# A change to a kernel

A Trainium2 kernel in Tile for eight cores. Each change is traced through the code before it is run; then its result is given, and at the end why.

## The inputs

From the reference program:

~~~python
kernel_name = 'mk_sandwich_d1_jaxref_r4_9863d5'
~~~

The reference program's inputs, by name, type and shape, before any split over the cores:

~~~text
L0_attn_hidden_states: bfloat16 [2, 2048, 1024]
L0_attn_w_qkv: bfloat16 [1536, 1024]
L0_attn_b_qkv: bfloat16 [1536]
L0_attn_w_dense: bfloat16 [1024, 1024]
L0_attn_b_dense: bfloat16 [1024]
L0_ffn_W_base: bfloat16 [1024, 1024]
L0_ffn_b_base: bfloat16 [1024]
L0_ffn_W_router: bfloat16 [8, 1024]
L0_ffn_A: bfloat16 [8, 16, 1024]
L0_ffn_B: bfloat16 [8, 1024, 16]
~~~

## The kernel

This version passes the check below. Parts that the changes do not touch are left out, as marked.

~~~python
import functools
import numpy as np
import ml_dtypes
from concourse import mybir
import concourse.bass as bass
from concourse.masks import make_identity
ACT = mybir.ActivationFunctionType
ALU = mybir.AluOpType
F32 = mybir.dt.float32
BF = mybir.dt.bfloat16
ALL8 = ("core_a", "core_b", "hbm")
EPS = 1e-5
SM_SCALE = 1.0 / 32.0
PACE = 0.46
SAFE_LO, SAFE_HI = 1e-25, 1e25
def input_shard_spec():
    return {
        "L0_attn_hidden_states": ("core_a", None, None),
        "L0_attn_w_qkv": (None, ALL8),
        "L0_attn_w_dense": (None, ("core_a", "core_b")),
        "L0_ffn_W_base": (None, ALL8),
        "L0_ffn_W_router": (None, ALL8),
        "L0_ffn_A": (None, None, ALL8),
        "L0_ffn_B": (None, ALL8, None),
    }
def _rope_table():
    inv = (1.0 / 1000000.0 ** (np.arange(0, 32, 2, dtype=np.float32) / 32)).astype(np.float32)
    d = np.arange(128) % 32
    tab = np.zeros((4, 128, 2, 512), np.float32)
    for c in range(4):
        tok = ((4 * np.arange(8)[:, None] + c) * 64 + np.arange(64)[None, :]).reshape(-1).astype(np.float32)
        ang = (tok[None, :] * inv[d % 16][:, None]).astype(np.float32)
        tab[c, :, 0] = np.cos(ang)
        tab[c, :, 1] = np.where(d < 16, -1.0, 1.0)[:, None] * np.sin(ang)
    return tab.astype(ml_dtypes.bfloat16)
def _consts():
    t = np.zeros((128, 320), np.float32)
    for k in range(128):
        t[k, k] = 1.0
        t[k, 128 + (k ^ 16)] = 1.0
        t[k, 256 + k % 64 + 1 : 320] = -1e30
    return t.astype(ml_dtypes.bfloat16)
def _select():
    t = np.zeros((16, 8, 128), np.float32)
    for g in range(8):
        t[g, g] = 1.0
        t[8 + g, g] = 1.0
    return t.astype(ml_dtypes.bfloat16)
def kernel(tc, ins, outs):
    nc = tc.nc
    x_in = ins["L0_attn_hidden_states"]
    w_qkv, b_qkv = ins["L0_attn_w_qkv"], ins["L0_attn_b_qkv"]
    w_dense, b_dense = ins["L0_attn_w_dense"], ins["L0_attn_b_dense"]
    W_base, b_base = ins["L0_ffn_W_base"], ins["L0_ffn_b_base"]
    W_router, A_in, B_in = ins["L0_ffn_W_router"], ins["L0_ffn_A"], ins["L0_ffn_B"]
    out = outs[0]
    G = [list(range(8))]
    pid_sp = nc.sync.partition_id()
    pid_dv = nc.vector.partition_id()
    rope_dram = nc.inline_tensor(_rope_table(), name="rope_tab")
    const_dram = nc.inline_tensor(_consts(), name="const_tab")
    sel_dram = nc.inline_tensor(_select(), name="sel_tab")
    c_sp = nc.sync.snap(pid_sp % 4)
    c_dv = nc.vector.snap(pid_dv % 4)
    b4_sp = nc.sync.snap(pid_sp // 4 * 4)
    b4_dv = nc.vector.snap(pid_dv // 4 * 4)
    VG = nc.dram_tensor("vgather", [8, 9, 64, 264], BF)
    OB = [nc.dram_tensor("ogather%d" % t, [8, 128, 1024], BF) for t in range(4)]
    with (
        tc.tile_pool(name="const", bufs=1) as cst,
        tc.tile_pool(name="wts", bufs=1) as wts,
        tc.tile_pool(name="work", bufs=2) as wk,
        tc.tile_pool(name="pp", bufs=4) as ppool,
        tc.tile_pool(name="small", bufs=3) as sm,
        tc.tile_pool(name="psS", bufs=2, space=bass.MemoryType.PSUM) as psS,
        tc.tile_pool(name="psV", bufs=2, space=bass.MemoryType.PSUM) as psV,
        tc.tile_pool(name="psO", bufs=2, space=bass.MemoryType.PSUM) as psO,
    ):
        WKV = wts.tile([128, 8, 512], BF, name="WKV")
        WQ = wts.tile([128, 8, 1024], BF, name="WQ")
        WD = wts.tile([128, 8, 1024], BF, name="WD")
        WF = wts.tile([128, 8, 1288], BF, name="WF")
        KG = wts.tile([128, 72, 2, 64], BF, name="KG")
        KGv = KG[:].rearrange("p (r b) h k -> p r b (h k)", r=8)
        FL = wts.tile([128, 8, 16], BF, name="FL")
        shared = [WKV[:], WQ[:], WD[:], WF[:], KG[:], FL[:], VG[:]] + [o[:] for o in OB]
        with tc.collective(replica_groups=G, shared_outs=shared, sems=18) as cc:
            sems = list(cc.sems)
            def bcast(dst, src, pattern, acq):
                s = sems.pop(0)
                inc = cc.remote_dma_broadcast_einops(dst, src, remote_sem=s, repeat=pattern)
                cc.wait_inc(s, inc, acquire=[acq])
            ctab = cst.tile([128, 320], BF, name="ctab")
            ident, perm, cmask = ctab[:, 0:128], ctab[:, 128:256], ctab[:, 256:320]
            w_nat = wts.tile([96, 16, 128], BF, name="w_nat")
            wv = w_qkv[:, :].rearrange("(k e p) f -> p e k f", k=8, e=2)
            wnv = w_nat[:].rearrange("p (k e) f -> p e k f", e=2)
            nc.scalar.dma_start(out=wnv[:, 1], in_=wv[:, 1])
            nc.scalar.dma_start(out=ctab[:], in_=const_dram[:, :])
            nc.scalar.dma_start(out=wnv[:, 0], in_=wv[:, 0])
            brow = cst.tile([12, 128], BF, name="brow")
            bview = b_qkv[:].rearrange("(h k s d) -> h s k d", h=2, k=4, s=6, d=32)
            for h in range(2):
                nc.scalar.dma_start(
                    out=brow[h * 6 : h * 6 + 6, :].rearrange("o (k d) -> o k d", k=4), in_=bview[h]
                )
            bv = cst.tile([1, 256], BF, name="bv")
            nc.scalar.dma_start(
                out=bv[:].rearrange("o (k d) -> o k d", k=8),
                in_=b_qkv[:].rearrange("(o k s d) -> o s k d", o=1, k=8, s=6)[:, 5],
            )
            xt = wts.tile([128, 4, 1024], BF, name="xt")
            xv = x_in[0].rearrange("(t jj c i) f -> c jj i t f", c=4, i=64, jj=2)
            rope = cst.tile([128, 2, 512], BF, name="rope")
            for lo, hi in ((0, 1), (1, 4)):
                for jj in range(2):
                    nc.sync.dma_start(
                        out=xt[jj * 64 : jj * 64 + 64, lo:hi, :],
                        in_=xv[bass.ds(c_sp, 1), jj, :, lo:hi].rearrange("c i t f -> (c i) t f"),
                    )
                if lo == 0:
                    nc.sync.dma_start(
                        out=rope[:], in_=rope_dram[bass.ds(c_sp, 1)].rearrange("c p s t -> (c p) s t")
                    )
            ones1 = cst.tile([1, 128], BF, name="ones1")
            nc.gpsimd.memset(ones1[:], 1.0)
            onesb = cst.tile([128, 128], BF, name="onesb")
            nc.gpsimd.memset(onesb[:], 1.0)
            mhalf = cst.tile([128, 1], F32, name="mhalf")
            nc.gpsimd.memset(mhalf[:], -0.5)
            iota8 = cst.tile([128, 8], F32, name="iota8")
            for e in range(8):
                nc.gpsimd.memset(iota8[:, e : e + 1], float(e))
            zero = cst.tile([64, 264], BF, name="zero")
            nc.gpsimd.memset(zero[:], 0.0)
            nc.gpsimd.memset(KGv[:, :, 0, :], 0.0)
            nc.scalar.dma_start(out=VG[:, 0, :, :].rearrange("r p f -> p r f"), in_=zero[:].unsqueeze(1).broadcast_to([64, 8, 264]))
            def psum_o(dt_, n):
                t_ = psO.tile([128, 512], F32, tag="o", name="po")
                return t_[:].bitcast(dt_)[:, :n] if dt_ != F32 else t_[:, :n]
            def stage(n):
                return wk.tile([128, 1288], BF, tag="stage", name="stage", bufs=3)[:, :n]
            ptw = [None, None]
            for e in (1, 0):
                ptw[e] = psS.tile([128, 1024], F32, tag="S", name="ptw")[:].bitcast(BF)[:, 0:1024]
                for n in range(8):
                    nc.tensor.transpose(ptw[e][:, n * 96 : n * 96 + 96], w_nat[:, 2 * n + e, :], ident[0:96, 0:96])
            ev, od = (p[:, 0:768].rearrange("p (k s d) -> p s k d", k=8, s=3) for p in ptw)
            mkv = stage(512)
            nc.scalar.copy(out=mkv[:, 0:256].rearrange("p (k d) -> p k d", k=8), in_=od[:, 1])
            nc.scalar.copy(out=mkv[:, 256:512].rearrange("p (k d) -> p k d", k=8), in_=od[:, 2])
            bcast(WKV[:], mkv, "R p c -> S p R c", WKV[:])
            mq = stage(1024)
            mqv = mq.rearrange("p (h b k d) -> p b h k d", h=2, b=4, k=4)
            for s in range(4):
                src = (ev[:, s] if s < 3 else od[:, 0]).rearrange("p (h k) d -> p h k d", h=2)
                nc.scalar.copy(out=mqv[:, (s % 2) * 2 + s // 2], in_=src)
            bcast(WQ[:], mq, "R p c -> S p R c", WQ[:])
            biasT = cst.tile([128, 10], F32, name="biasT")
            pt = psum_o(BF, 1024)
            nc.tensor.transpose(pt[:, 0:12], brow[:], ident[0:12, 0:12])
            bsrc = pt[:, 0:12].rearrange("p (h s) -> p h s", h=2)
            for h in range(2):
                nc.vector.tensor_copy(
                    out=biasT[:, 4 * h : 4 * h + 4].rearrange("p (q e) -> p q e", q=2),
                    in_=bsrc[:, h, 0:4].rearrange("p (e q) -> p q e", e=2),
                )
            nc.vector.tensor_copy(out=biasT[:, 8:10], in_=bsrc[:, :, 4])
            def rstd_of(mv):
                r = sm.tile([128, 1], F32, tag="rstd", name="rstd")
                ve = sm.tile([128, 1], F32, tag="ve", name="ve")
                nc.gpsimd.tensor_scalar(out=ve[:], in0=mv[:, 1:2], scalar1=EPS, scalar2=None, op0=ALU.add)
                nc.gpsimd.tensor_tensor(out=r[:], in0=ve[:], in1=mhalf[:], op=ALU.pow)
                return r
            def normed(dst, src):
                st = sm.tile([128, 2, 6], F32, tag="st", name="st")
                mv = sm.tile([128, 2], F32, tag="mv", name="mv")
                for i in range(2):
                    nc.vector.bn_stats(out=st[:, i, :], in_=src[:, i * 512 : i * 512 + 512])
                nc.vector.bn_aggr(out=mv[:], in_=st[:].rearrange("p a b -> p (a b)"))
                r = rstd_of(mv)
                nc.vector.tensor_scalar(
                    out=dst, in0=src, scalar1=mv[:, 0:1], scalar2=r[:], op0=ALU.subtract, op1=ALU.mult
                )
            def transposed(dst, src):
                pt = psum_o(BF, 1024)
                for k in range(8):
                    nc.tensor.transpose(pt[:, k * 128 : k * 128 + 128], src[:, k * 128 : k * 128 + 128], ident)
                nc.vector.tensor_copy(out=dst.rearrange("p k c -> p (k c)"), in_=pt)
            def rope_apply(dst3, ps, bias_cols, nblk, t):
                n = nblk * 128
                qb = wk.tile([128, 512], BF, tag="qb", name="qb")
                nc.vector.tensor_tensor(
                    out=qb[:, :n].rearrange("p (b t) -> p b t", b=nblk),
                    in0=ps.rearrange("p (b t) -> p b t", b=nblk),
                    in1=bias_cols.unsqueeze(2).broadcast_to([128, nblk, 128]),
                    op=ALU.add,
                )
                rot = psum_o(F32, n)
                nc.tensor.matmul(rot, lhsT=perm, rhs=qb[:, :n], start=True, stop=True)
                t1 = wk.tile([128, 512], BF, tag="t1", name="t1")
                t2 = wk.tile([128, 512], BF, tag="t2", name="t2")
                cos = rope[:, 0, t * 128 : t * 128 + 128].unsqueeze(1).broadcast_to([128, nblk, 128])
                sin = rope[:, 1, t * 128 : t * 128 + 128].unsqueeze(1).broadcast_to([128, nblk, 128])
                v3 = lambda a: a[:, :n].rearrange("p (b t) -> p b t", b=nblk)
                nc.vector.tensor_tensor(out=v3(t1), in0=v3(qb), in1=cos, op=ALU.mult)
                nc.vector.tensor_tensor(out=v3(t2), in0=rot.rearrange("p (b t) -> p b t", b=nblk), in1=sin, op=ALU.mult)
                nc.vector.tensor_tensor(
                    out=dst3,
                    in0=t1[:, :n].rearrange("p (b j q) -> p b j q", b=nblk, j=2),
                    in1=t2[:, :n].rearrange("p (b j q) -> p b j q", b=nblk, j=2),
                    op=ALU.add,
                )
            VGf = VG[:, :, :, :].rearrange("r b p f -> (r b) p f")
            src_dv, src_sp = [], []
            for r in range(4):
                for eng, c, b4, dst in ((nc.vector, c_dv, b4_dv, src_dv), (nc.sync, c_sp, b4_sp, src_sp)):
                    if r == 0:
                        dst.append(eng.snap((b4 + c) * 9 + 1))
                    else:
                        dst.append(eng.snap((b4 + (c + r) % 4) * 9 + (c + r) // 4))
            is3 = nc.sync.snap((c_sp + 1) // 4)
            row3 = nc.sync.snap((b4_sp + 3) * 9)
            xnT, Kd, Vd = [], {}, {}
            KX = wts.tile([128, 2, 2, 64], BF, name="KX")
            VX56 = wts.tile([128, 264], BF, name="VX56")
            VX7 = wts.tile([128, 264], BF, name="VX7")
            def norm_x(t):
                xn = wk.tile([128, 1024], BF, tag="xn", name="xn")
                normed(xn[:], xt[:, t, :])
                xT = wts.tile([128, 8, 128], BF, name="xnT%d" % t)
                transposed(xT[:], xn[:])
                xnT.append(xT)
            def piece(t):
                xT = xnT[t]
                kvps = psum_o(F32, 512)
                kps, vps = kvps[:, 0:256], kvps[:, 256:512]
                for h in range(2):
                    for k in range(8):
                        nc.tensor.matmul(
                            kps[:, h * 128 : h * 128 + 128],
                            lhsT=WKV[:, k, h * 128 : h * 128 + 128],
                            rhs=xT[:, k, :],
                            start=(k == 0),
                            stop=(k == 7),
                        )
                    yield 0.44
                for k in range(8):
                    nc.tensor.matmul(vps, lhsT=xT[:, k, :], rhs=WKV[:, k, 256:512], start=(k == 0), stop=False)
                    if k == 3:
                        yield 0.44
                nc.tensor.matmul(vps, lhsT=ones1[:], rhs=bv[:], start=False, stop=True)
                yield 0.6
                kown = wk.tile([128, 2, 2, 64], BF, tag="kown", name="kown")
                rope_apply(kown[:].rearrange("p j h q -> p h j q"), kps, biasT[:, 8:10], 2, t)
                vown = wk.tile([128, 8, 33], BF, tag="vown", name="vown")
                nc.gpsimd.memset(vown[:, :, 32:33], 1.0)
                nc.vector.tensor_copy(out=vown[:, :, 0:32], in_=vps.rearrange("p (k d) -> p k d", k=8))
                kdst = KGv[:, :, 1 + 2 * t : 3 + 2 * t, :].rearrange("p r b f -> p r (b f)")
                bcast(kdst, kown[:].rearrange("p j h q -> p (j h q)"), "R p f -> S p R f", kdst)
                vdst = VG[:, 1 + 2 * t : 3 + 2 * t, :, :].rearrange("r b p f -> r (b p) f")
                bcast(vdst, vown[:].rearrange("p k d -> p (k d)"), "R p f -> S R p f", vdst)
                kd = wts.tile([128, 2, 2, 4, 64], BF, name="Kd%d" % t)
                vd = wts.tile([128, 2, 2, 264], BF, name="Vd%d" % t)
                for r in range(4):
                    nc.vector.tensor_copy(out=kd[:, :, :, r, :], in_=KG[:, bass.ds(src_dv[r] + 2 * t, 2)])
                    nc.sync.dma_start(
                        out=vd[(r % 2) * 64 : (r % 2) * 64 + 64, :, r // 2, :],
                        in_=VGf[bass.ds(src_sp[r] + 2 * t, 2)].rearrange("b p f -> p b f"),
                    )
                for i in range(2):
                    Kd[2 * t + i] = kd[:, i]
                    Vd[2 * t + i] = vd[:, i]
                if t < 2:
                    nc.vector.tensor_copy(
                        out=KX[:, :, t, :],
                        in_=KG[:, bass.ds((b4_dv + 3) * 9 + 2 + 2 * t, 1)].rearrange("p b h k -> p (b h) k"),
                    )
                todo = (
                    ((VX56[0:64], row3 + is3 * 2), (VX56[64:128], row3 + 2), (VX7[0:64], row3 + 2)),
                    ((VX7[64:128], row3 + is3 * 4),),
                )
                for dst, off in todo[t] if t < 2 else ():
                    nc.sync.dma_start(out=dst, in_=VGf[bass.ds(off, 1)].rearrange("b p f -> (b p) f"))
            bd_b = cst.tile([128, 1024], BF, name="bd_b")
            bb_b = cst.tile([128, 1024], BF, name="bb_b")
            def tail_weights():
                wd_nat = wts.tile([128, 8, 2, 64], BF, name="wd_nat")
                h2_sp = nc.sync.snap(pid_sp % 2)
                wdv = w_dense[:, :].rearrange("(n p) (k h d) -> h p n k d", p=128, k=2, h=2)
                for k in range(2):
                    nc.sync.dma_start(
                        out=wd_nat[:, :, k, :], in_=wdv[bass.ds(h2_sp, 1), :, :, k].rearrange("h p n d -> (h p) n d")
                    )
                wb_nat = wts.tile([128, 8, 128], BF, name="wb_nat")
                nc.sync.dma_start(out=wb_nat[:], in_=W_base[:, :].rearrange("(n p) d -> p n d", p=128))
                a_nat = wts.tile([128, 128], BF, name="a_nat")
                nc.sync.dma_start(out=a_nat[:], in_=A_in[:, :, :].rearrange("e r d -> (e r) d"))
                r_nat = wts.tile([8, 128], BF, name="r_nat")
                nc.sync.dma_start(out=r_nat[:], in_=W_router[:, :])
                bb_nat = wts.tile([128, 8, 16], BF, name="bb_nat")
                nc.sync.dma_start(out=bb_nat[:], in_=B_in[:, :, :].rearrange("e o r -> o e r"))
                nc.sync.dma_start(out=bd_b[:], in_=b_dense[:].rearrange("(o f) -> o f", o=1).broadcast_to([128, 1024]))
                nc.sync.dma_start(out=bb_b[:], in_=b_base[:].rearrange("(o f) -> o f", o=1).broadcast_to([128, 1024]))
                md = stage(1024)
                pt = psum_o(BF, 1024)
                for n in range(8):
                    nc.tensor.transpose(
                        pt[:, n * 128 : n * 128 + 128], wd_nat[:, n].rearrange("p k d -> p (k d)"), ident
                    )
                nc.vector.tensor_copy(out=md, in_=pt)
                yield 0.5
                bcast(WD[:], md, "R p f -> S p R f", WD[:])
                mf = stage(1288)
                pt = psum_o(BF, 1024)
                for n in range(8):
                    nc.tensor.transpose(pt[:, n * 128 : n * 128 + 128], wb_nat[:, n], ident)
                nc.vector.tensor_copy(out=mf[:, 0:1024], in_=pt)
                yield 0.5
                pt = psum_o(BF, 1024)
                nc.tensor.transpose(pt[:, 0:128], a_nat[:], ident)
                nc.tensor.transpose(pt[:, 128:136], r_nat[:], ident[0:8, 0:8])
                nc.tensor.transpose(pt[:, 136:264], bb_nat[:].rearrange("p e r -> p (e r)"), ident)
                nc.vector.tensor_copy(out=mf[:, 1024:1288], in_=pt[:, 0:264])
                yield 0.2
                bcast(WF[:], mf, "R p f -> S p R f", WF[:])
            QT = [wts.tile([128, 2, 2, 4, 64], BF, name="QT%d" % t) for t in range(4)]
            def project_q(t):
                for h in range(2):
                    qps = psO.tile([128, 512], F32, tag="o", name="po")
                    for blk in range(4):
                        for k in range(8):
                            nc.tensor.matmul(
                                qps[:, blk * 128 : blk * 128 + 128],
                                lhsT=WQ[:, k, (h * 4 + blk) * 128 : (h * 4 + blk) * 128 + 128],
                                rhs=xnT[t][:, k, :],
                                start=(k == 0),
                                stop=(k == 7),
                            )
                        yield 0.44
                    rope_apply(
                        QT[t][:, :, h].rearrange("p j b q -> p b j q"), qps[:], biasT[:, 4 * h : 4 * h + 4], 4, t
                    )
            PX = [wts.tile([128, 1024], BF, name="PX%d" % u) for u in range(2)]
            REC = wts.tile([128, 16, 8], F32, name="REC")
            ctxT = {}
            def attention(slots, maxima=None):
                todo = []
                step = 0
                def flush(upto):
                    while todo and todo[0][0] <= upto:
                        todo.pop(0)[1]()
                for j in slots:
                    t, jj = j // 2, j % 2
                    if jj == 0:
                        ctxT[t] = wk.tile([128, 8, 128], BF, tag="ctxT", name="ctxT", bufs=4)
                    yield ("slot", j)
                    mrow = maxima(j) if maxima is not None else None
                    for u in range(2):
                        tiles = [(j, 0), (j, 1)] + [(i, a) for i in range(max(0, j - 3), j) for a in range(2)]
                        if j == 5 or j == 7:
                            tiles.append("x")
                        if j == 6:
                            tiles.append("x6")
                        grp = Group(j, u, len(tiles))
                        diag = None
                        for n, tl in enumerate(tiles):
                            if tl == "x6" and mrow is None:
                                part = (PX[u][64:128], VX56[64:128])
                            else:
                                part = scores(j, u, tl, mrow)
                                step += 1
                            last = n == len(tiles) - 1
                            if n == 0:
                                diag = part
                            else:
                                todo.append((step + 2, functools.partial(grp.weigh, *part)))
                            if last:
                                todo.append((step + 2, functools.partial(grp.weigh, *diag)))
                                todo.append((step + 2, grp.normalise))
                                todo.append((step + 3, grp.transpose))
                            flush(step)
                            yield None
                flush(step + 9)
            def scores(j, u, tl, mrow):
                t, jj = j // 2, j % 2
                q = QT[t]
                S = psS.tile([128, 1024], F32, tag="S", name="S")
# ... lines 389 to 394 left out
                for h in range(2):
                    for bk in range(2):
# ... lines 397 to 400 left out
                        if tl == "x" and j == 5 or tl == "x6":
                            mine = slice(64, 128) if tl == "x6" else slice(0, 64)
                            nc.tensor.matmul(o[mine], lhsT=KX[rows, h, 0, :], rhs=rhs, start=True, stop=last)
                            if mrow is None:
                                rhs6 = QT[3][rows, 0, h].rearrange("p b q -> p (b q)")
                                nc.tensor.matmul(o[64:128], lhsT=KX[rows, h, 0, :], rhs=rhs6, start=True, stop=True)
                        elif tl == "x":
                            nc.tensor.matmul(
                                o, lhsT=KX[rows, h].rearrange("p n k -> p (n k)"), rhs=rhs, start=True, stop=last
                            )
                        else:
                            i, a = tl
                            lk = Kd[i][rows, h, 2 * a : 2 * a + 2, :].rearrange("p r k -> p (r k)")
                            nc.tensor.matmul(o, lhsT=lk, rhs=rhs, start=True, stop=last)
                        if mrow is not None:
                            for p in range(2):
                                g = bk * 4 + h * 2 + p
                                nc.tensor.matmul(
                                    S[krows, g * 128 : g * 128 + 128],
                                    lhsT=SEL[0][:, g, krows],
                                    rhs=mrow[u][:],
                                    start=False,
                                    stop=True,
                                    skip_group_check=True,
                                )
                if mrow is not None:
# ... lines 427 to 429 left out
                if tl == "x" and j == 5 and mrow is None:
                    P = PX[u]
                elif tl == (j, 0):
                    P = ppool.tile([128, 1024], BF, tag="Pd", name="Pd", bufs=2)
                else:
                    P = ppool.tile([128, 1024], BF, tag="P", name="P")
# ... lines 436 to 453 left out
            class Group:
                def __init__(self, j, u, count):
                    self.j, self.u, self.count, self.n = j, u, count, 0
                    self.bank = None
                def weigh(self, P, V):
                    if self.bank is None:
                        self.bank = psV.tile([128, 512], F32, tag="acc", name="acc")
# ... lines 461 to 475 left out
                def normalise(self):
                    rec = REC[:, 2 * self.j + self.u, :].unsqueeze(2)
                    nc.vector.reciprocal(out=rec, in_=self.acc[:, :, 32:33])
                    self.cn = wk.tile([128, 8, 32], BF, tag="cn", name="cn")
                    nc.vector.tensor_tensor(
                        out=self.cn[:], in0=self.acc[:, :, 0:32], in1=rec.broadcast_to([128, 8, 32]), op=ALU.mult
                    )
                def transpose(self):
                    t, jj = self.j // 2, self.j % 2
                    pt = self.bank[:, 264:392].bitcast(BF)
                    cf = self.cn[:].rearrange("p g d -> p (g d)")
                    for h in range(2):
                        nc.tensor.transpose(pt[:, h * 128 : h * 128 + 128], cf[:, h * 128 : h * 128 + 128], ident)
                    dst = ctxT[t][:].rearrange("p (h u e) t -> p u h e t", h=2, u=2)[:, self.u]
                    nc.vector.tensor_copy(
                        out=dst[:, :, :, jj * 64 : jj * 64 + 64], in_=pt.rearrange("p (h e q) -> p h e q", h=2, e=2)
                    )
                    done.add((self.j, self.u))
            done, SEL = set(), [None]
            def row_maxima(j):
                t, jj = j // 2, j % 2
                out_ = []
                for u in range(2):
                    mneg = sm.tile([128, 8], F32, tag="mneg", name="mneg")
                    for bk in range(2):
                        rows = slice(32 * (2 * u + bk), 32 * (2 * u + bk) + 32)
                        for h in range(2):
                            for p in range(2):
                                g = bk * 4 + h * 2 + p
                                lq = QT[t][rows, jj, h, 2 * p : 2 * p + 2, :].rearrange("p e q -> p (e q)")
                                S = psS.tile([128, 1024], F32, tag="S", name="S")
# ... lines 507 to 516 left out
                                m2 = sm.tile([128, 2], F32, tag="m2", name="m2")
# ... lines 518 to 531 left out
                    mhl = sm.tile([128, 16], BF, tag="mhl", name="mhl")
# ... lines 533 to 536 left out
                    mT = sm.tile([16, 128], BF, tag="mT", name="mT")
# ... lines 538 to 540 left out
            def post(t, fin, tail=False):
                y = wk.tile([128, 1024], BF, tag="y", name="y")
# ... lines 543 to 553 left out
                yn = wk.tile([128, 1024], BF, tag="yn", name="yn")
                normed(yn[:], y[:])
                x1 = wk.tile([128, 1024], BF, tag="x1", name="x1")
                (nc.vector if tail else nc.gpsimd).tensor_tensor(out=x1[:], in0=yn[:], in1=xt[:, t, :], op=ALU.add)
                xn = wk.tile([128, 1024], BF, tag="xn", name="xn")
                normed(xn[:], x1[:])
                xT = wk.tile([128, 8, 128], BF, tag="x1T", name="x1T")
# ... lines 561 to 568 left out
                lg = sm.tile([128, 8], F32, tag="lg", name="lg")
                nc.vector.tensor_copy(out=lg[:], in_=hp[:, 128:136])
                mx = sm.tile([128, 8], F32, tag="mx", name="mx")
                ix = sm.tile([128, 8], mybir.dt.uint32, tag="ix", name="ix")
                nc.vector.max_with_indices(mx[:], ix[:], lg[:])
                ixf = sm.tile([128, 2], F32, tag="ixf", name="ixf")
                nc.vector.tensor_copy(out=ixf[:], in_=ix[:, 0:2])
                df = sm.tile([128, 1], F32, tag="df", name="df")
                nc.vector.tensor_tensor(out=df[:], in0=mx[:, 1:2], in1=mx[:, 0:1], op=ALU.subtract)
                ee = sm.tile([128, 1], F32, tag="ee", name="ee")
                nc.scalar.activation(out=ee[:], in_=df[:], func=ACT.Exp)
                ep = sm.tile([128, 1], F32, tag="ep", name="ep")
                nc.vector.tensor_scalar(out=ep[:], in0=ee[:], scalar1=1.0, scalar2=0.5, op0=ALU.add, op1=ALU.mult)
                ww = sm.tile([128, 2], F32, tag="ww", name="ww")
                nc.vector.reciprocal(out=ww[:, 0:1], in_=ep[:])
                nc.vector.tensor_tensor(out=ww[:, 1:2], in0=ww[:, 0:1], in1=ee[:], op=ALU.mult)
                g1 = sm.tile([128, 8], F32, tag="g1", name="g1")
                g2 = sm.tile([128, 8], F32, tag="g2", name="g2")
# ... lines 587 to 593 left out
                hw = sm.tile([128, 128], BF, tag="hw", name="hw")
# ... lines 595 to 600 left out
                y2 = wk.tile([128, 1024], BF, tag="y", name="y")
                for n in range(2):
                    ps = psum_o(F32, 512)
                    for k in range(8):
                        nc.tensor.matmul(
                            ps, lhsT=xT[:, k, :], rhs=WF[:, k, n * 512 : n * 512 + 512], start=(k == 0), stop=False
                        )
                        if k % 2:
                            yield 0.44
                    if n == 0:
                        pt = psum_o(BF, 1024)
                        nc.tensor.transpose(pt[:, 0:128], hw[:], ident)
                        hwT = sm.tile([128, 128], BF, tag="hwT", name="hwT")
                        nc.vector.tensor_copy(out=hwT[:], in_=pt[:, 0:128])
                        yield ("gap", 1)
                    nc.tensor.matmul(ps, lhsT=hwT[:], rhs=WF[:, 4 * n : 4 * n + 4, 1160:1288], start=False, stop=True)
                    nc.vector.tensor_tensor(
                        out=y2[:, n * 512 : n * 512 + 512], in0=ps, in1=bb_b[:, n * 512 : n * 512 + 512], op=ALU.add
                    )
                yn = wk.tile([128, 1024], BF, tag="yn", name="yn")
                normed(yn[:], y2[:])
                yield 0.2
                fin.append(wk.tile([128, 1024], BF, tag="fin", name="fin"))
                (nc.vector if tail else nc.gpsimd).tensor_tensor(out=fin[0][:], in0=yn[:], in1=x1[:], op=ALU.add)
            def store(t):
                for b in range(2):
                    ov = out[b].rearrange("(j c i) f -> j c i f", c=4, i=64)
                    for jj in range(2):
                        nc.sync.dma_start(
                            out=ov[2 * t + jj], in_=OB[t][4 * b : 4 * b + 4, jj * 64 : jj * 64 + 64, :]
                        )
            def finish(t, tail=False):
                while not {(2 * t + jj, u) for jj in range(2) for u in range(2)} <= done:
                    yield ("gap", 1)
                fin = []
                yield from post(t, fin, tail)
                bcast(OB[t][:, :, :], fin[0][:], "R p f -> S R p f", OB[t][:, :, :])
                store(t)
            def drain(g):
                for _ in g:
                    pass
            class Thread:
                def __init__(self, *parts):
                    self.parts, self.sleep = list(parts), 0
                def advance(self, keep=0):
                    while len(self.parts) > keep:
                        try:
                            got = next(self.parts[0])
                        except StopIteration:
                            self.parts.pop(0)
                            continue
                        if isinstance(got, tuple):
                            self.sleep = got[1]
                            return None
                        return got
                    return None
            def kv(t):
                norm_x(t)
                yield 0.5
                yield from piece(t)
            order = tc.manual_schedule(engines={mybir.EngineType.PE, mybir.EngineType.Activation})
            order.__enter__()
            drain(kv(0))
            drain(project_q(0))
            drain(kv(1))
            early = Thread(project_q(1), kv(2), project_q(2), kv(3), project_q(3))
            late = Thread(tail_weights(), finish(0), finish(1), finish(2))
            left = {2: 4, 4: 2, 6: 0}
            credit = 0.0
            for got in attention(range(8)):
                if got is not None:
                    if got[1] in left:
                        while len(early.parts) > left[got[1]]:
                            early.sleep = 0
                            early.advance(left[got[1]])
                    continue
                credit = min(credit + PACE, 1.0)
                for th in (early, late):
                    th.sleep -= 1
                for th in (early, late):
                    while credit > 0 and th.sleep <= 0:
                        cost = th.advance()
                        if cost is None:
                            break
                        credit -= cost
            while early.parts or late.parts:
                for th in (early, late):
                    th.advance()
            order.__exit__(None, None, None)
            rr = sm.tile([128, 2], F32, tag="rr", name="rr")
            recf = REC[:].rearrange("p n g -> p (n g)")
            nc.vector.tensor_reduce(out=rr[:, 0:1], in_=recf, axis=mybir.AxisListType.X, op=ALU.min)
            nc.vector.tensor_reduce(out=rr[:, 1:2], in_=recf, axis=mybir.AxisListType.X, op=ALU.max)
            bad = sm.tile([128, 2], BF, tag="bad", name="bad")
            nc.vector.tensor_scalar(
# ... lines 696 to 700 left out
            fps = psum_o(F32, 2)
            nc.tensor.matmul(fps, lhsT=onesb[:], rhs=bad[:], start=True, stop=True)
            fl = sm.tile([128, 16], BF, tag="fl", name="fl")
            nc.gpsimd.memset(fl[:], 0.0)
            nc.vector.tensor_copy(out=fl[:, 0:2], in_=fps)
            bcast(FL[:], fl[:], "R p f -> S p R f", FL[:])
            fsum = sm.tile([128, 1], F32, tag="fsum", name="fsum")
            nc.vector.tensor_reduce(
                out=fsum[:], in_=FL[:].rearrange("p r f -> p (r f)"), axis=mybir.AxisListType.X, op=ALU.add
            )
            flag = sm.tile([128, 1], mybir.dt.int32, tag="flag", name="flag")
            nc.vector.tensor_copy(out=flag[:], in_=fsum[:])
            drain(finish(3, tail=True))
            unsafe = nc.values_load(flag[0:1, 0:1], min_val=0, max_val=4096)
            with tc.If(unsafe > 0):
                SEL[0] = stage(1024)[0:16, :].rearrange("p (g m) -> p g m", g=8)
                nc.sync.dma_start(out=SEL[0], in_=sel_dram[:, :, :])
                VMa, VMb = stage(1024)[0:1, :], stage(1288)[0:1, :]
                VM = [(VMa, VMb)[i // 4][:, (i % 4) * 256 : (i % 4) * 256 + 256] for i in range(8)]
                VMX = VMb[:, 1024:1280]
# ... lines 721 to 734 left out
                for t in range(4):
# ... lines 736 to 740 left out
                    )
                cc.wait_inc(again, total, acquire=[o[:] for o in OB])
                for t in range(4):
                    store(t)
~~~

## The check

Each version is built for the chip and then run in the instruction-level simulator with its race detector on. The run must end, and the outputs must be finite and agree with the reference within bounds. A version can fail by a data race, a semaphore race, a deadlock, NaN or inf, wrong values, a read of memory that it has not written, or a refusal by the build. The simulator fills memory that was never written with NaN and refuses most reads of bytes that still belong to an earlier tile. Tile gives a tile its slot at its first write; tiles of one tag take their slots in the order in which the code first writes them, while other ready work may be reordered; a deadlock over slots is found when the kernel is built.

## Change 1, to the kernel above

~~~diff
--- before.py
+++ after.py
@@ -11,6 +11,7 @@
 ALL8 = ("core_a", "core_b", "hbm")
 EPS = 1e-5
 SM_SCALE = 1.0 / 32.0
+IN_ORDER = {mybir.EngineType.PE, mybir.EngineType.Activation, mybir.EngineType.DVE}
 PACE = 0.46
 SAFE_LO, SAFE_HI = 1e-25, 1e25
 def input_shard_spec():
@@ -84,12 +85,13 @@
         KGv = KG[:].rearrange("p (r b) h k -> p r b (h k)", r=8)
         FL = wts.tile([128, 8, 16], BF, name="FL")
         shared = [WKV[:], WQ[:], WD[:], WF[:], KG[:], FL[:], VG[:]] + [o[:] for o in OB]
-        with tc.collective(replica_groups=G, shared_outs=shared, sems=18) as cc:
+        with tc.collective(replica_groups=G, shared_outs=shared, sems=20) as cc:
             sems = list(cc.sems)
             def bcast(dst, src, pattern, acq):
                 s = sems.pop(0)
                 inc = cc.remote_dma_broadcast_einops(dst, src, remote_sem=s, repeat=pattern)
                 cc.wait_inc(s, inc, acquire=[acq])
+            warm_in = cst.tile([1, 8], F32, name="warm_in")
             ctab = cst.tile([128, 320], BF, name="ctab")
             ident, perm, cmask = ctab[:, 0:128], ctab[:, 128:256], ctab[:, 256:320]
             w_nat = wts.tile([96, 16, 128], BF, name="w_nat")
@@ -98,30 +100,26 @@
             nc.scalar.dma_start(out=wnv[:, 1], in_=wv[:, 1])
             nc.scalar.dma_start(out=ctab[:], in_=const_dram[:, :])
             nc.scalar.dma_start(out=wnv[:, 0], in_=wv[:, 0])
-            brow = cst.tile([12, 128], BF, name="brow")
-            bview = b_qkv[:].rearrange("(h k s d) -> h s k d", h=2, k=4, s=6, d=32)
-            for h in range(2):
-                nc.scalar.dma_start(
-                    out=brow[h * 6 : h * 6 + 6, :].rearrange("o (k d) -> o k d", k=4), in_=bview[h]
-                )
-            bv = cst.tile([1, 256], BF, name="bv")
-            nc.scalar.dma_start(
-                out=bv[:].rearrange("o (k d) -> o k d", k=8),
-                in_=b_qkv[:].rearrange("(o k s d) -> o s k d", o=1, k=8, s=6)[:, 5],
-            )
+            nc.vector.memset(warm_in[:], 0.0)
+            nc.scalar.activation(out=warm_in[:], in_=warm_in[:], func=ACT.Exp)
             xt = wts.tile([128, 4, 1024], BF, name="xt")
             xv = x_in[0].rearrange("(t jj c i) f -> c jj i t f", c=4, i=64, jj=2)
-            rope = cst.tile([128, 2, 512], BF, name="rope")
-            for lo, hi in ((0, 1), (1, 4)):
+            def load_x(lo, hi):
                 for jj in range(2):
                     nc.sync.dma_start(
                         out=xt[jj * 64 : jj * 64 + 64, lo:hi, :],
                         in_=xv[bass.ds(c_sp, 1), jj, :, lo:hi].rearrange("c i t f -> (c i) t f"),
                     )
-                if lo == 0:
-                    nc.sync.dma_start(
-                        out=rope[:], in_=rope_dram[bass.ds(c_sp, 1)].rearrange("c p s t -> (c p) s t")
-                    )
+            load_x(0, 1)
+            brow = cst.tile([12, 128], BF, name="brow")
+            bview = b_qkv[:].rearrange("(h k s d) -> h s k d", h=2, k=4, s=6, d=32)
+            for h in range(2):
+                nc.sync.dma_start(out=brow[h * 6 : h * 6 + 6, :].rearrange("o (k d) -> o k d", k=4), in_=bview[h])
+            bv = cst.tile([1, 256], BF, name="bv")
+            nc.sync.dma_start(
+                out=bv[:].rearrange("o (k d) -> o k d", k=8),
+                in_=b_qkv[:].rearrange("(o k s d) -> o s k d", o=1, k=8, s=6)[:, 5],
+            )
             ones1 = cst.tile([1, 128], BF, name="ones1")
             nc.gpsimd.memset(ones1[:], 1.0)
             onesb = cst.tile([128, 128], BF, name="onesb")
@@ -134,12 +132,17 @@
             zero = cst.tile([64, 264], BF, name="zero")
             nc.gpsimd.memset(zero[:], 0.0)
             nc.gpsimd.memset(KGv[:, :, 0, :], 0.0)
-            nc.scalar.dma_start(out=VG[:, 0, :, :].rearrange("r p f -> p r f"), in_=zero[:].unsqueeze(1).broadcast_to([64, 8, 264]))
             def psum_o(dt_, n):
                 t_ = psO.tile([128, 512], F32, tag="o", name="po")
                 return t_[:].bitcast(dt_)[:, :n] if dt_ != F32 else t_[:, :n]
             def stage(n):
                 return wk.tile([128, 1288], BF, tag="stage", name="stage", bufs=3)[:, :n]
+            order = tc.manual_schedule(engines=IN_ORDER)
+            order.__enter__()
+            def warm(n):
+                ps = psS.tile([128, 1024], F32, tag="S", name="warm")
+                for _ in range(n):
+                    nc.tensor.matmul(ps[:, 0:320], lhsT=ident, rhs=ctab[:], start=True, stop=True)
             ptw = [None, None]
             for e in (1, 0):
                 ptw[e] = psS.tile([128, 1024], F32, tag="S", name="ptw")[:].bitcast(BF)[:, 0:1024]
@@ -148,14 +151,22 @@
             ev, od = (p[:, 0:768].rearrange("p (k s d) -> p s k d", k=8, s=3) for p in ptw)
             mkv = stage(512)
             nc.scalar.copy(out=mkv[:, 0:256].rearrange("p (k d) -> p k d", k=8), in_=od[:, 1])
-            nc.scalar.copy(out=mkv[:, 256:512].rearrange("p (k d) -> p k d", k=8), in_=od[:, 2])
+            nc.vector.tensor_copy(out=mkv[:, 256:512].rearrange("p (k d) -> p k d", k=8), in_=od[:, 2])
             bcast(WKV[:], mkv, "R p c -> S p R c", WKV[:])
             mq = stage(1024)
-            mqv = mq.rearrange("p (h b k d) -> p b h k d", h=2, b=4, k=4)
-            for s in range(4):
-                src = (ev[:, s] if s < 3 else od[:, 0]).rearrange("p (h k) d -> p h k d", h=2)
-                nc.scalar.copy(out=mqv[:, (s % 2) * 2 + s // 2], in_=src)
-            bcast(WQ[:], mq, "R p c -> S p R c", WQ[:])
+            mqv = mq.rearrange("p (h b k d) -> p h b k d", h=2, b=4, k=4)
+            for h in range(2):
+                for s in range(4):
+                    srcq = (ev[:, s] if s < 3 else od[:, 0]).rearrange("p (h k) d -> p h k d", h=2)
+                    nc.scalar.copy(out=mqv[:, h, (s % 2) * 2 + s // 2], in_=srcq[:, h])
+                wq = WQ[:, :, h * 512 : h * 512 + 512]
+                bcast(wq, mq[:, h * 512 : h * 512 + 512], "R p c -> S p R c", wq)
+            rope = cst.tile([128, 2, 512], BF, name="rope")
+            for dst in (rope[0:1, 0, 0:1], xt[0:1, 1, 0:1], xt[64:65, 1, 0:1], zero[0:1, 0:1]):
+                nc.vector.tensor_scalar(out=dst, in0=mkv[0:1, 0:1], scalar1=0.0, scalar2=None, op0=ALU.mult)
+            nc.sync.dma_start(out=rope[:], in_=rope_dram[bass.ds(c_sp, 1)].rearrange("c p s t -> (c p) s t"))
+            load_x(1, 4)
+            nc.sync.dma_start(out=VG[:, 0, :, :].rearrange("r p f -> p r f"), in_=zero[:].unsqueeze(1).broadcast_to([64, 8, 264]))
             biasT = cst.tile([128, 10], F32, name="biasT")
             pt = psum_o(BF, 1024)
             nc.tensor.transpose(pt[:, 0:12], brow[:], ident[0:12, 0:12])
@@ -187,7 +198,7 @@
                 for k in range(8):
                     nc.tensor.transpose(pt[:, k * 128 : k * 128 + 128], src[:, k * 128 : k * 128 + 128], ident)
                 nc.vector.tensor_copy(out=dst.rearrange("p k c -> p (k c)"), in_=pt)
-            def rope_apply(dst3, ps, bias_cols, nblk, t):
+            def rope_apply(dst3, ps, bias_cols, nblk, t, first=False):
                 n = nblk * 128
                 qb = wk.tile([128, 512], BF, tag="qb", name="qb")
                 nc.vector.tensor_tensor(
@@ -196,8 +207,10 @@
                     in1=bias_cols.unsqueeze(2).broadcast_to([128, nblk, 128]),
                     op=ALU.add,
                 )
+                yield ("gap", 1)
                 rot = psum_o(F32, n)
                 nc.tensor.matmul(rot, lhsT=perm, rhs=qb[:, :n], start=True, stop=True)
+                yield 0.22
                 t1 = wk.tile([128, 512], BF, tag="t1", name="t1")
                 t2 = wk.tile([128, 512], BF, tag="t2", name="t2")
                 cos = rope[:, 0, t * 128 : t * 128 + 128].unsqueeze(1).broadcast_to([128, nblk, 128])
@@ -228,9 +241,12 @@
             def norm_x(t):
                 xn = wk.tile([128, 1024], BF, tag="xn", name="xn")
                 normed(xn[:], xt[:, t, :])
+                yield ("gap", 4)
                 xT = wts.tile([128, 8, 128], BF, name="xnT%d" % t)
                 transposed(xT[:], xn[:])
                 xnT.append(xT)
+                yield 0.5
+                yield ("gap", 1)
             def piece(t):
                 xT = xnT[t]
                 kvps = psum_o(F32, 512)
@@ -251,15 +267,16 @@
                         yield 0.44
                 nc.tensor.matmul(vps, lhsT=ones1[:], rhs=bv[:], start=False, stop=True)
                 yield 0.6
-                kown = wk.tile([128, 2, 2, 64], BF, tag="kown", name="kown")
-                rope_apply(kown[:].rearrange("p j h q -> p h j q"), kps, biasT[:, 8:10], 2, t)
                 vown = wk.tile([128, 8, 33], BF, tag="vown", name="vown")
                 nc.gpsimd.memset(vown[:, :, 32:33], 1.0)
                 nc.vector.tensor_copy(out=vown[:, :, 0:32], in_=vps.rearrange("p (k d) -> p k d", k=8))
+                kown = wk.tile([128, 2, 2, 64], BF, tag="kown", name="kown")
+                yield from rope_apply(kown[:].rearrange("p j h q -> p h j q"), kps, biasT[:, 8:10], 2, t)
                 kdst = KGv[:, :, 1 + 2 * t : 3 + 2 * t, :].rearrange("p r b f -> p r (b f)")
                 bcast(kdst, kown[:].rearrange("p j h q -> p (j h q)"), "R p f -> S p R f", kdst)
                 vdst = VG[:, 1 + 2 * t : 3 + 2 * t, :, :].rearrange("r b p f -> r (b p) f")
                 bcast(vdst, vown[:].rearrange("p k d -> p (k d)"), "R p f -> S R p f", vdst)
+            def gather(t):
                 kd = wts.tile([128, 2, 2, 4, 64], BF, name="Kd%d" % t)
                 vd = wts.tile([128, 2, 2, 264], BF, name="Vd%d" % t)
                 for r in range(4):
@@ -338,7 +355,7 @@
                                 stop=(k == 7),
                             )
                         yield 0.44
-                    rope_apply(
+                    yield from rope_apply(
                         QT[t][:, :, h].rearrange("p j b q -> p b j q"), qps[:], biasT[:, 4 * h : 4 * h + 4], 4, t
                     )
             PX = [wts.tile([128, 1024], BF, name="PX%d" % u) for u in range(2)]
@@ -378,7 +395,7 @@
                             if last:
                                 todo.append((step + 2, functools.partial(grp.weigh, *diag)))
                                 todo.append((step + 2, grp.normalise))
-                                todo.append((step + 3, grp.transpose))
+                                todo.append((step + 4, grp.transpose))
                             flush(step)
                             yield None
                 flush(step + 9)
@@ -655,17 +672,20 @@
                         return got
                     return None
             def kv(t):
-                norm_x(t)
-                yield 0.5
+                yield from norm_x(t)
                 yield from piece(t)
-            order = tc.manual_schedule(engines={mybir.EngineType.PE, mybir.EngineType.Activation})
-            order.__enter__()
-            drain(kv(0))
+                yield ("gap", 7)
+                gather(t)
+            warm(10)
+            drain(norm_x(0))
+            warm(8)
+            drain(piece(0))
+            warm(16)
             drain(project_q(0))
-            drain(kv(1))
-            early = Thread(project_q(1), kv(2), project_q(2), kv(3), project_q(3))
+            gather(0)
+            early = Thread(kv(1), project_q(1), kv(2), project_q(2), kv(3), project_q(3))
             late = Thread(tail_weights(), finish(0), finish(1), finish(2))
-            left = {2: 4, 4: 2, 6: 0}
+            left = {2: 4, 4: 2, 5: 0}
             credit = 0.0
             for got in attention(range(8)):
                 if got is not None:
~~~

### Trace

**Step 1. Hunks.**
1. `IN_ORDER` adds `EngineType.DVE` to the in-order set.
2. `sems=20` replaces 18; `warm_in` [1,8] F32 is added.
3. `brow` and `bv` loads move to sync; an Exp on `warm_in`; `load_x`.
4. The VG block-0 DMA moves; manual order is entered before `ptw`; `warm` writes PSUM tag "S".
5. Half of `mkv` is copied by VectorE; WQ goes out in two broadcasts; four one-element writes precede the `rope`, `xt[:,1:4]` and VG loads.
6. `rope_apply` and `norm_x` become generators with gaps; `vown` is read before `rope_apply`; `gather` leaves `piece`.
7. `grp.transpose` is due at step+4.
8. `kv(1)` joins `early`; `left` becomes `{2: 4, 4: 2, 5: 0}`.

**Step 2. Semaphores.** Are there enough? Printed pops: WKV 1, WQ 2, K and V 4×2 = 8, WD and WF 2, FL 1, OB 4, which makes 18. `again` in the fallback needs one more, set up in unseen lines. The old count was 17 plus that one, equal to 18; now it is 19 of 20. Each `bcast` pops its own, so the two WQ halves cannot fill each other's count. One spare is harmless.

**Step 3. Warm exp.** `nc.vector.memset(warm_in[:], 0.0)` writes all 8 elements before `nc.scalar.activation` reads them. exp(0) is finite and nobody reads the result.

**Step 4. Two engines on one PSUM bank.** `ptw[1]` is used through `[:, 0:1024]` in BF, 2048 bytes, one bank. `nc.scalar.copy(... od[:, 1])` and `nc.vector.tensor_copy(... od[:, 2])` both read it. The Trainium skill's PSUM page says that two reads by different engines on one bank and quadrant also collide. Does anything order them? Both go through the same tile, and Tile serializes any same-bank pair of engines within a tensor, so the VectorE copy waits for the first ScalarE copy, and the later `od[:, 0]` read waits for VectorE. All of these follow program order, so there is no cycle. PSUM reads in BF are legal for VectorE.

**Step 5. WQ halves.** `mqv` is now "p h b k d" of the same (h b k d) layout, so h=0 fills columns 0–511 and h=1 columns 512–1023. For h=1, s=3: source `od[:,0]`, block (3%2)*2+3//2 = 3, shape [128,4,32] both sides. `wq = WQ[:, :, h*512 : h*512+512]` has shape [128,8,512], matching "S p R c" with source [128,512]. `project_q` reads `(h * 4 + blk) * 128`, inside the half whose `acquire=[wq]` covers it. The strided destination resembles `kdst`. Layout agrees.

**Step 6. One-element gates.** `tensor_scalar(out=dst, in0=mkv[0:1,0:1], scalar1=0.0, op0=mult)`: `mkv[0,0]` was written by the ScalarE copy. Destinations start at partitions 0 and 64; there is only one tensor input, so the two-input quadrant hazard does not arise. Could a gate's value survive in data? `rope[0,0,0]` is overwritten by the full load; `xt[0,1,0]` and `xt[64,1,0]` lie in `lo:hi = 1:4` and are overwritten by `load_x(1, 4)`. `zero[0,0]` becomes ±0 from a finite weight, which is still zero; the VG DMA follows and depends on it. `norm_x(0)` reads `xt[:,0]`, which other writes loaded.

**Step 7. VG block 0 and moved loads.** The zero DMA is written before any `gather` read of VGf in program order, and VG is tracked memory as before. `rope` is created before the first `rope_apply` runs. `brow` is loaded before its transpose.

**Step 8. Warm matmuls.** `ps[:,0:320]` F32 is 1280 bytes, inside one 2048-byte bank. Tag "S" has 2 slots, both `ptw`; their last readers are the `mq` copies, which ScalarE performs without needing any later PE work. The slot frees, `warm(10)` runs, and its tile is never read, so it frees at the last matmul.

**Step 9. Generator call sites.** Does any caller now leave a generator unrun? `rope_apply`: `yield from` in `piece` and `project_q`. `norm_x`: `yield from` in `kv`, `drain(norm_x(0))`. `piece(0)` drained; `gather` is plain and called directly. None is dropped.

**Step 10. Availability per slot.** `early` has six parts. At slot 2 it is advanced to 4 left: `kv(1)` with `gather(1)`, and `project_q(1)` done. Slot 4: two left, t=2 complete. Slot 5: none left, so `QT[3]`, which the "x" tile of j=5 reads through `rhs6`, is written. `KX` and `VX7` come from gathers 0 and 1. Slots 0 and 1 need only t=0. `advance(keep)` returns on a gap, and the loop calls it again; the parts of `early` are finite generators, so it terminates.

**Step 11. psO slots under interleaving.** Formerly `early` never slept, so it ate all credit before `late`; now `late` runs in its gaps. With 2 "o" slots, can both threads block PE order? `late` holds `ps` over `yield 0.44` and then needs a second slot for `pt`. Inside the attention loop it runs only with credit left, hence with `early` asleep or empty; after that loop `early` is already empty. Early's gaps are after `normed` (only `xn`), after `xnT`, inside `rope_apply` after the `qb` add, and before `gather`. At the `qb` gap `kvps` has no later reader, since `vown` is now copied first; `qps` likewise. So sleeping `early` holds no "o" slot. Conversely, with `late` holding one `ps`, `early` needs one at a time: `pt`, `kvps`, then `rot`, `qps`, then `rot`. Slots come from a free pool, so the held one is skipped. Post's first part is left out; the printed rest holds one at its yields. The suspected cycle does not form.

**Step 12. Other shared tags.** "xn" has 2: one held by `early` over gap 4, one by `late`. "stage" has 3: `mkv`, `mq`, `md`; `mf` waits for a completed broadcast. `qb`, `t1`, `t2` belong to `early` alone.

**Step 13. Transpose at step+4.** Group 0 of j=0 ends at step 2: weigh and normalise at 4, transpose at 6. The next group's first weigh is queued at step 4, due 6, behind it in the FIFO. So nothing is delayed, "acc" has at most two live banks, and `cn` (2) is released before a third. `flush(step + 9)` covers the end. `done` is set only after the copy.

**Step 14. VectorE in order.** Could order block across cores? Each `gather(t)` copy waits for K from all cores, and every core's broadcast of t rests on VectorE work earlier in the same program order. Induction over t closes it; Pool steps in `rstd_of` depend only on earlier VectorE results.

**Step 15. Weighing.** No fault found. The riskiest access is the interleaved use of the two "o" slots, closed by `vown` being copied before the gap in `rope_apply`; next is the shared `od` bank, ordered by Tile. Some doubt stays with the unseen part of `post`. The forecast is a pass.

Verdict before the run: it passes the check (chance of passing: 82 in 100).

### Result

The version passed the check.

## Why change 1 passed

A near version read memory that it had not written, or went out of bounds:

~~~text
concourse.bass_interp.WorkerFailure: Worker process crashed during simulation: 8 (exit code 1)
Worker 8 raised RuntimeError: Attempt to read data for sbuf tensor QT3_226 (id: 35) accessed memory that's uninitialized
~~~

From that version to this one:

~~~diff
--- before.py
+++ after.py
@@ -686,5 +686,5 @@
             early = Thread(kv(1), project_q(1), kv(2), project_q(2), kv(3), project_q(3))
             late = Thread(tail_weights(), finish(0), finish(1), finish(2))
-            left = {2: 4, 4: 2, 6: 0}
+            left = {2: 4, 4: 2, 5: 0}
             credit = 0.0
             for got in attention(range(8)):
~~~

The easiest place to break is the "x" tile of slot 5. There `scores` takes `rhs6 = QT[3][rows, 0, h]`, so `project_q(3)` must already stand earlier in the code. `if got[1] in left` with `5: 0` ensures it: at the mark of slot 5 it empties `early` before any tile of that slot.

The near version has `6: 0` and stops with a read of uninitialized `QT3_226`. That constant is the only difference, so the message pins the cause; the exact reading instruction is not printed, and `rhs6` is the likely one.

`6: 0` also stands in the earlier passing kernel, where pacing protected it. `kv(3)` plus `project_q(3)` cost 2.42 + 3.52 = 5.94, slot 4 has 16 steps worth 16 × 0.46 = 7.36, and `early`, which never slept, drew credit first.

After the change the two parts cost 2.64 + 3.96 = 6.60 and carry gaps of 4 + 1 + 1 + 7 + 1 + 1 = 15 steps. Only 24 steps run from the mark of slot 4 to the first "x" tile, credit is capped at 1.0, and `late` spends it in the gaps. The rule comes from the code's pacing and the message.

On a chip. No chip run of this version is shown, and a pass in the simulator leaves that open.

The trace in hindsight. The forecast was right. Step 10 decided it: it tied `QT[3]`, through `rhs6`, to the forced emptying at slot 5. It did not work out that the old `6: 0` would now fail.

Two side statements are too wide. Step 12, "belong to `early` alone": the drained `piece(0)` and `project_q(0)` also use `qb`, `t1` and `t2`. Step 14, "depend only on earlier VectorE results": `rstd_of` also reads `mhalf`, set by `nc.gpsimd.memset`, and its own `ve`. Step 1's "`vown` is read before `rope_apply`" is a slip: `vps` is read there and `vown` is written by that copy. None of these changes the outcome.

Step 2's nineteenth semaphore, for `again`, rests on left-out lines, and step 11 leaves the first part of `post` open. The pass shows that the build found no slot deadlock and that there were enough semaphores.

To carry over. When gaps are added to a paced background thread, recheck each forced-completion mark against the earliest reader of what that thread writes, including a reader such as `rhs6` that takes a later tile's data ahead of its own slot.
